# A change to a kernel

A Trainium2 kernel in Tile. Each change is traced through the code before it is run; then its result is given, and at the end why.

## The inputs

From the reference program:

~~~python
kernel_name = 'mk_prb_d1_jaxref_r4_1b7da6'
~~~

The reference program's inputs, by name, type and shape:

~~~text
L0_attn_hidden_states: float32 [1, 2048, 1024]
L0_attn_in_proj_w: float32 [10304, 1024]
L0_attn_conv_weight: float32 [6144, 4]
L0_attn_conv_bias: float32 [6144]
L0_attn_dt_bias: float32 [64]
L0_attn_A_log: float32 [64]
L0_attn_D: float32 [64]
L0_attn_norm_weight: float32 [4096]
L0_attn_out_proj_w: float32 [1024, 4096]
L0_ffn_W_base: float32 [1024, 1024]
L0_ffn_b_base: float32 [1024]
L0_ffn_W_router: float32 [8, 1024]
L0_ffn_A: float32 [8, 16, 1024]
L0_ffn_B: float32 [8, 1024, 16]
~~~

## The kernel

This version passes the check below. Parts that the changes do not touch are left out, as marked.

~~~python
from contextlib import ExitStack
import concourse.bass as bass
import concourse.tile as tile
from concourse import mybir
from concourse.masks import make_identity
from concourse._compat import with_exitstack
F32 = mybir.dt.float32
AF = mybir.ActivationFunctionType
ALU = mybir.AluOpType
AX = mybir.AxisListType
L = 2048
DM = 1024
H = 64
HP = 64
G = 8
HG = H // G
INNER = H * HP
NCT = 48
KW = 4
NE = 8
RANK = 16
SCALING = 2.0
EPS = 1e-5
P = 128
TS = 1024
NS = L // TS
TB = 512
Q = 128
NQ = TB // Q
KT = DM // P
KH = KT // 2
NW = 12
PRE = 5
POST = 2
NSM = H + NE + NE * RANK
# ... lines 36 to 53 left out
):
    nc = tc.nc
    dram = ctx.enter_context(tc.tile_pool(name="dram", bufs=1, space=bass.MemoryType.DRAM))
    const = ctx.enter_context(tc.tile_pool(name="const", bufs=1))
    op = ctx.enter_context(tc.tile_pool(name="op", bufs=1))
    wp = ctx.enter_context(tc.tile_pool(name="wp", bufs=NW))
    ev = ctx.enter_context(tc.tile_pool(name="ev", bufs=4))
    sums = ctx.enter_context(tc.tile_pool(name="sums", bufs=1))
    ps_proj = ctx.enter_context(tc.tile_pool(name="ps_proj", bufs=4, space=bass.MemoryType.PSUM))
    ps_one = ctx.enter_context(tc.tile_pool(name="ps_one", bufs=1, space=bass.MemoryType.PSUM))
    scan_ctx = ExitStack()
    p1 = scan_ctx.enter_context(tc.tile_pool(name="p1", bufs=1))
    p2 = scan_ctx.enter_context(tc.tile_pool(name="p2", bufs=2))
    def mm(*args, **kw):
        tc.keep_in_program_order(nc.tensor.matmul(*args, **kw))
    def transpose(out, in_):
        tc.keep_in_program_order(nc.tensor.transpose(out, in_, ident))
    ones = const.tile([P, P], F32, name="ones")
    nc.vector.memset(ones, 1.0)
    ident = const.tile([P, P], F32, name="ident")
    make_identity(nc, ident)
    eps = const.tile([P, 1], F32, name="eps")
    nc.vector.memset(eps, EPS)
    x_view = xT.rearrange("(k p) l -> p k l", p=P)
    piece_of = {}
    def load_piece(s, i, tag, pool):
        t = pool.tile([P, KT, 2, Q], F32, tag=tag, name=f"piece_{s}_{i}")
        if s == 0:
            for h in range(2):
                nc.sync.dma_start(
                    t[:, 4 * h : 4 * h + 4].rearrange("p k n q -> p k (n q)"),
                    x_view[:, 4 * h : 4 * h + 4, i * 2 * Q : (i + 1) * 2 * Q],
                )
        else:
            for n in range(2):
                at = s * TS + n * TB + i * Q
                nc.sync.dma_start(t[:, :, n, :], x_view[:, :, at : at + Q])
        piece_of[s, i] = t
    load_piece(0, 0, "rawx", p1)
    load_piece(0, 1, "sg", p1)
    load_piece(0, 2, "xg", p2)
    load_piece(0, 3, "xg", p2)
    wsm = p1.tile([P, KT, NSM], F32, name="wsm")
    nc.sync.dma_start(wsm, w_small)
    dtb = p1.tile([P, H], F32, name="dtb")
    nc.sync.dma_start(dtb, dt_bias.to_broadcast([P, H]))
    na = p1.tile([P, H], F32, name="na")
    nc.sync.dma_start(na, a_log.to_broadcast([P, H]))
    cw = p1.tile([P, NCT, KW], F32, name="cw")
    nc.sync.dma_start(cw, conv_w)
    cb = p1.tile([P, NCT], F32, name="cb")
    nc.sync.dma_start(cb, conv_b)
    dsk = p1.tile([P, INNER // P], F32, name="dsk")
    nc.sync.dma_start(dsk, d_skip)
    nw = p1.tile([P, INNER // P], F32, name="nw")
    nc.sync.dma_start(nw, norm_w)
    bb = const.tile([P, KT], F32, name="bb")
    nc.sync.dma_start(bb, b_base)
    ops_of = {}
    def op_tile(j, name):
        return op.tile([P, KH, TB], F32, tag=f"op{j}", name=name)
    ops_of["x", 0] = [op_tile(j, f"op_{j}_0") for j in range(7)]
    xop_d = [dram.tile([P, KH, TB], F32, tag=f"xop_{j}", name=f"xop_{j}") for j in range(7)]
    def load_ops(s):
        ops = [None] * 7
        for j in (0, 5, 4, 1, 6, 2, 3):
            ops[j] = op_tile(j, f"op_{j}_{s}")
            nc.sync.dma_start(ops[j], xop_d[j])
        ops_of["x", s] = ops
    def normal(part, by, alu, out=None):
        nc.vector.tensor_tensor(
            part if out is None else out, part,
            by.unsqueeze(1).to_broadcast([P, part.shape[1], 2 * Q]), alu,
        )
    def ln_first(i):
        flat = piece_of[0, i].rearrange("p k n q -> p k (n q)")
        bank = ("aux", "y", "e", "st")[i]
        ps = ps_one.tile([P, 2 * Q], F32, tag=bank, name=f"ps_mean_0_{i}")
        for k in range(KT):
            mm(ps, ones, flat[:, k, :], start=(k == 0), stop=(k == KT - 1))
        mean = p2.tile([P, 2 * Q], F32, tag="state", name=f"mean_0_{i}")
        nc.scalar.activation(mean, ps, AF.Copy, scale=1.0 / DM)
        sqs = []
        for h in range(2):
            normal(flat[:, 4 * h : 4 * h + 4, :], mean, ALU.subtract)
            for k in (4 * h, 4 * h + 2):
                sq = ev.tile([P, 2, 2 * Q], F32, tag="ev", name=f"lsq_0_{i}_{k}")
                nc.scalar.activation(sq, flat[:, k : k + 2, :], AF.Square)
                sqs.append(sq)
        yield
        ps = ps_one.tile([P, 2 * Q], F32, tag=bank, name=f"ps_var_0_{i}")
        for k in range(KT):
            mm(ps, ones, sqs[k // 2][:, k % 2, :], start=(k == 0), stop=(k == KT - 1))
        std = p1.tile([P, 2 * Q], F32, tag="xdd", name=f"std_0_{i}")
        nc.scalar.activation(std, ps, AF.Sqrt, bias=eps, scale=1.0 / DM)
        nc.vector.reciprocal(std, std)
        cols = slice((i % 2) * 2 * Q, (i % 2 + 1) * 2 * Q)
        for h, j in enumerate((0, 1) if i < 2 else (6, 2)):
            normal(flat[:, 4 * h : 4 * h + 4, :], std, ALU.mult, ops_of["x", 0][j][:, :, cols])
        yield
    def first_sums():
        b11, b21, b22, t4, t1, t2, b12 = ops_of["x", 0]
        nc.vector.tensor_tensor(t1, b12, b11, ALU.subtract)
        nc.vector.tensor_tensor(t2, b22, t1, ALU.subtract)
        nc.vector.tensor_tensor(t4, b21, t2, ALU.subtract)
        yield
        nc.vector.tensor_tensor(b12, b22, b12, ALU.subtract)
        yield
    def ln_next(s, i):
        t = piece_of[s, i]
        flat = t.rearrange("p k n q -> p k (n q)")
        def pairs_sum(parts):
            a, b = parts[0], parts[2]
            nc.vector.tensor_tensor(a, a, parts[1], ALU.add)
            nc.vector.tensor_tensor(b, b, parts[3], ALU.add)
            nc.vector.tensor_tensor(a, a, b, ALU.add)
            return a
        def over_channels(of, name):
            ps = ps_one.tile([P, 2 * Q], F32, tag="aux", name=f"ps_{name}_{s}_{i}")
            for k in range(2):
                mm(ps, ones, of[:, k, :], start=(k == 0), stop=(k == 1))
            return ps
        a, b = (
            ev.tile([P, 2, 2 * Q], F32, tag="ev", name=f"half_{s}_{i}_{j}") for j in range(2)
        )
        nc.vector.tensor_tensor(a, flat[:, 0:2, :], flat[:, 2:4, :], ALU.add)
        nc.vector.tensor_tensor(b, flat[:, 4:6, :], flat[:, 6:8, :], ALU.add)
        nc.vector.tensor_tensor(a, a, b, ALU.add)
        yield
        ps = over_channels(a, "mean")
        mean = p2.tile([P, 2 * Q], F32, tag="lnst", name=f"mean_{s}_{i}")
        nc.scalar.activation(mean, ps, AF.Copy, scale=1.0 / DM)
        yield
        sqs = []
        for h in range(2):
            normal(flat[:, 4 * h : 4 * h + 4, :], mean, ALU.subtract)
            for k in (4 * h, 4 * h + 2):
                sq = ev.tile([P, 2, 2 * Q], F32, tag="ev", name=f"lsq_{s}_{i}_{k}")
                nc.scalar.activation(sq, flat[:, k : k + 2, :], AF.Square)
                sqs.append(sq)
        sq = pairs_sum(sqs)
        yield
        ps = over_channels(sq, "var")
        std = p2.tile([P, 2 * Q], F32, tag="lnst", name=f"std_{s}_{i}")
        nc.scalar.activation(std, ps, AF.Sqrt, bias=eps, scale=1.0 / DM)
        nc.vector.reciprocal(std, std)
        for h in range(2):
            normal(flat[:, 4 * h : 4 * h + 4, :], std, ALU.mult)
        yield
        b11, b12 = t[:, 0:KH, 0, :], t[:, 0:KH, 1, :]
        b21, b22 = t[:, KH:KT, 0, :], t[:, KH:KT, 1, :]
        cols = slice(i * Q, (i + 1) * Q)
        t4, t1, t2, t3 = (
            ev.tile([P, KH, Q], F32, tag="ev", name=f"t_{s}_{i}_{j}") for j in range(4)
        )
        nc.vector.tensor_tensor(t1, b12, b11, ALU.subtract)
        nc.vector.tensor_tensor(t2, b22, t1, ALU.subtract)
        nc.vector.tensor_tensor(t4, b21, t2, ALU.subtract)
        nc.vector.tensor_tensor(t3, b22, b12, ALU.subtract)
        for j, src in enumerate((b11, b21, b22, t4, t1, t2, t3)):
            nc.sync.dma_start(xop_d[j][:, :, cols], src)
        yield
    dt_of, tot_of, decay_d = {}, {}, {}
    hw_d = dram.tile([P, L], F32, tag="hw_d", name="hw_d")
    def small_mm(ps, x_of):
        for k in range(KT):
            mm(ps, x_of(k), wsm[:, k, :], start=(k == 0), stop=(k == KT - 1))
    def small(s, i, chunks, sm, home):
        if s not in dt_of:
            dt_of[s] = p2.tile([P, 2 * NQ, H], F32, tag="dt", name=f"dt_{s}")
            tot_of[s] = p2.tile([P, 2 * NQ, H], F32, tag="tot", name=f"tot_{s}")
        nch = sm.shape[1]
        n = f"{s}_{i}"
        def tile(what, shape):
            pool, tag = home[what]
            return pool.tile(shape, F32, tag=tag, name=f"{what}_{n}")
        dt, u, u2, po = (tile(w, [P, nch, H]) for w in ("dtp", "u", "u2", "po"))
        nc.vector.tensor_tensor(
            dt, sm[:, :, 0:H], dtb.unsqueeze(1).to_broadcast([P, nch, H]), ALU.add
        )
        nc.vector.scalar_tensor_tensor(u, dt, -1.0, dt, ALU.mult, ALU.max)
        nc.scalar.activation(u, u, AF.Exp, scale=-1.0)
        nc.vector.tensor_scalar(dt, dt, 0.0, None, ALU.max)
        nc.vector.tensor_scalar(u2, u, 2.0, None, ALU.add)
        nc.vector.reciprocal(u2, u2)
        nc.vector.tensor_tensor(u, u, u2, ALU.mult)
        nc.vector.tensor_tensor(u2, u, u, ALU.mult)
        nc.vector.tensor_scalar(po, u2, 1.0 / 19.0, None, ALU.mult)
        for k in range(8, 0, -1):
            nc.vector.scalar_tensor_tensor(po, po, 1.0 / (2 * k + 1), u2, ALU.add, ALU.mult)
        nc.vector.scalar_tensor_tensor(po, po, 1.0, u, ALU.add, ALU.mult)
        dts = dt_of[s][:, chunks, :]
        nc.vector.scalar_tensor_tensor(dts, po, 2.0, dt, ALU.mult, ALU.add)
        at, ex = tile("at", [P, nch, H]), tile("ex", [P, nch, H])
        nc.vector.tensor_tensor(at, dts, na.unsqueeze(1).to_broadcast([P, nch, H]), ALU.mult)
        nc.scalar.activation(ex, at, AF.Exp)
        yield
        ps = ps_one.tile([P, nch, H], F32, tag="st", name=f"ps_tot_{n}")
        mm(
            ps.rearrange("p c h -> p (c h)"), ones, at.rearrange("p c h -> p (c h)"),
            start=True, stop=True,
# ... lines 255 to 257 left out
        for c0 in range(0, nch, NQ):
            m = min(NQ, nch - c0)
            ps = ps_one.tile([H, m, Q], F32, tag="aux", name=f"ps_da_{n}_{c0}")
# ... lines 261 to 269 left out
        da_d = dram.tile([nch, H, Q], F32, tag=f"da_d_{n}", name=f"da_d_{n}")
        nc.sync.dma_start(da_d.rearrange("c h t -> h c t"), da)
        run_d = dram.tile([nch, H, Q], F32, tag=f"run_d_{n}", name=f"run_d_{n}")
        nc.sync.dma_start(run_d.rearrange("c h t -> h c t"), run)
        for c, of in enumerate(range(2 * NQ)[chunks]):
# ... lines 275 to 278 left out
        def best(src, name):
            m = p1.tile([P, nch, 1], F32, tag=f"m_{name}", name=f"m_{name}_{n}")
            nc.vector.tensor_reduce(m, src, AX.X, ALU.max)
            oh = p1.tile([P, nch, NE], F32, tag=f"oh_{name}", name=f"oh_{name}_{n}")
            nc.vector.tensor_tensor(oh, src, m.to_broadcast([P, nch, NE]), ALU.is_equal)
            nc.vector.tensor_tensor(oh, oh, rank_b, ALU.mult)
            f = p1.tile([P, nch, 1], F32, tag="first", name=f"first_{name}_{n}")
            nc.vector.tensor_reduce(f, oh, AX.X, ALU.max)
            nc.vector.tensor_tensor(oh, oh, f.to_broadcast([P, nch, NE]), ALU.is_equal)
            return m, oh
        m1, oh1 = best(lg, "a")
        rest = p1.tile([P, nch, NE], F32, tag="rest", name=f"rest_{n}")
# ... lines 291 to 308 left out
        for c0 in range(0, nch, NQ):
            m = min(NQ, nch - c0)
            ps = ps_one.tile([P, m, Q], F32, tag="aux", name=f"ps_hw_{n}_{c0}")
# ... lines 312 to 318 left out
    def left_operands(key, quarters, fresh):
        q11, q12, q21, q22 = quarters
        t = {}
        def load(what, src):
            t[what] = wp.tile([P, KH, P], F32, tag="w", name=f"{what}_{key}")
            nc.sync.dma_start(t[what], src)
        def add(what, x, y, alu):
            t[what] = wp.tile([P, KH, P], F32, tag="w", name=f"{what}_{key}")
            nc.gpsimd.tensor_tensor(t[what], t[x], t[y], alu)
            d = dram.tile([P, KH, P], F32, tag=f"{what}_{key}", name=f"{what}_{key}_d")
            nc.sync.dma_start(d, t[what])
            kept[key, what] = d
# ... lines 331 to 347 left out
    def pair(key, name, quarters, ops, quarter, fresh, early=None):
        t = left_operands(key, quarters, fresh)
        ws = [t[i] for i in ("a11", "a12", "s4", "a22", "s1", "s2", "s3")]
        if early:
            early()
        yield
        ops = ops()
        pa, px, py = (
            ps_proj.tile([P, TB], F32, tag="proj", name=f"ps_{t}_{name}") for t in "axy"
        )
        def product(ps, i, first):
            for k in range(KH):
                mm(
                    ps, ws[i - 1][:, k, :], ops[i - 1][:, k, :],
                    start=(first and k == 0), stop=(k == KH - 1), skip_group_check=True,
                )
        def tmp(t):
            return sums.tile([P, TB], F32, tag=f"sum_{t}", name=f"{t}_{name}")
        product(pa, 1, True)
        s1 = tmp("s1")
        nc.scalar.copy(s1, pa)
        yield
        product(px, 6, True)
        s16 = tmp("s16")
        nc.vector.tensor_tensor(s16, px, s1, ALU.add)
        yield
        product(py, 5, True)
        s15 = tmp("s15")
        nc.vector.tensor_tensor(s15, py, s1, ALU.add)
        yield
        product(pa, 2, False)
        quarter(0, 0, pa, None)
        yield
        product(px, 7, False)
        quarter(1, 1, px, s15)
        yield
        product(py, 3, False)
        quarter(0, 1, py, s16)
        yield
        product(px, 4, False)
        quarter(1, 0, px, s1)
        yield
    def plain_pair(key, name, quarters, ops, quarter):
# ... lines 391 to 393 left out
        b11, b21, b22, _, _, _, b12 = ops()
        for n, (lo, hi) in enumerate(((b11, b21), (b12, b22))):
            for m in range(2):
                ps = ps_proj.tile([P, TB], F32, tag="proj", name=f"ps_p_{name}")
# ... lines 398 to 405 left out
    def stored(to, first_tile, s, func):
        def quarter(m, n, ps, add):
            e = ev.tile([P, TB], F32, tag="ev", name="ev")
            if add is None:
                nc.scalar.activation(e, ps, func)
            else:
                nc.vector.tensor_tensor(e, ps, add, ALU.add)
                if func != AF.Copy:
                    nc.scalar.activation(e, e, func)
            at = s * TS + n * TB
            nc.sync.dma_start(to[:, first_tile + m, at : at + TB], e)
        return quarter
    raw_d = [dram.tile([P, 6, L], F32, tag=f"raw_{g}", name=f"raw_{g}") for g in range(G)]
    gate_d = [dram.tile([P, 4, L], F32, tag=f"gate_{g}", name=f"gate_{g}") for g in range(G)]
    y_d = [dram.tile([P, 4, L], F32, tag=f"y_{g}", name=f"y_{g}") for g in range(G)]
    base_d = dram.tile([P, KT, L], F32, tag="base", name="base_d")
    first_d = dram.tile([P, KT, L], F32, tag="first", name="first_d")
    def halves(w0, w1):
        return w0[:, 0:KH, :], w0[:, KH:KT, :], w1[:, 0:KH, :], w1[:, KH:KT, :]
    def out_quarters(kb, dp):
        w0, w1 = w_out[2 * kb, dp], w_out[2 * kb + 1, dp]
        return w0[:, 0], w1[:, 0], w0[:, 1], w1[:, 1]
    def ahead(pairs):
        prev = None
        for p in pairs:
            next(p)
            if prev is not None:
                yield from prev
            prev = p
        yield from prev
# ... lines 436 to 460 left out
        for dp in range(4):
# ... lines 462 to 465 left out
    def kb_ops(s, kb, pool, tag):
        b = [[None] * 2 for _ in range(2)]
        for k, n, j in ((0, 0, 0), (0, 1, 6), (1, 1, 2), (1, 0, 1)):
            b[k][n] = pool.tile([P, KH, TB], F32, tag=f"{tag}{j}", name=f"yop_{s}_{kb}_{j}")
            at = s * TS + n * TB
            nc.sync.dma_start(b[k][n], y_d[2 * kb + k][:, :, at : at + TB])
        t1, t2, t4 = (
            pool.tile([P, KH, TB], F32, tag=f"{tag}{j}", name=f"yop_{s}_{kb}_{j}")
            for j in (4, 5, 3)
        )
        nc.vector.tensor_tensor(t1, b[0][1], b[0][0], ALU.subtract)
        nc.vector.tensor_tensor(t2, b[1][1], t1, ALU.subtract)
        nc.vector.tensor_tensor(b[0][1], b[1][1], b[0][1], ALU.subtract)
        nc.vector.tensor_tensor(t4, b[1][0], t2, ALU.subtract)
        ops_of[s, kb] = [b[0][0], b[1][0], b[1][1], t4, t1, t2, b[0][1]]
    N_IN = NS * (5 * G + 4) + 4
    stream = ahead(in_pairs())
    done = 0
    def products(n, side):
        nonlocal done
        left = list(side)
        for i in range(n):
            next(stream)
            done += 1
            take = -(-len(left) // (n - i))
            for step in left[:take]:
                step()
            left = left[take:]
        for step in left:
            step()
    def steps(gen, n):
        return [lambda: next(gen, None) for _ in range(n)]
    xbc_of = {}
    raw_of = {}
    def load_raw(s, g, half):
        n = f"{s}_{g}_{half}"
        rx = p1.tile([P, 4, TB + KW - 1], F32, tag="rawx", name=f"rawx_{n}")
        rb = p1.tile([P, 2, TB + KW - 1], F32, tag="rawb", name=f"rawb_{n}")
        at = s * TS + half * TB
        if at == 0:
            nc.vector.memset(rx[:, :, 0 : KW - 1], 0.0)
            nc.vector.memset(rb[:, :, 0 : KW - 1], 0.0)
            nc.sync.dma_start(rb[:, :, KW - 1 :], raw_d[g][:, 4:6, 0:TB])
            nc.sync.dma_start(rx[:, :, KW - 1 :], raw_d[g][:, 0:4, 0:TB])
        else:
            src = raw_d[g][:, :, at - KW + 1 : at + TB]
            nc.sync.dma_start(rb, src[:, 4:6])
            nc.sync.dma_start(rx, src[:, 0:4])
        raw_of[s, g, half] = rx, rb
    def conv(s, g, half):
        rx, rb = raw_of.pop((s, g, half))
        n = f"{s}_{g}_{half}"
        xg = p2.tile([P, 4, TB], F32, tag="xg", name=f"xg_{n}")
        bc = p2.tile([P, 2, TB], F32, tag="bc", name=f"bc_{n}")
        xbc_of[s, g, half] = xg, bc
        for dst, raw, tis in (
            (bc, rb, (32 + g, 40 + g)), (xg, rx, [4 * g + j for j in range(4)]),
        ):
            for i, ti in enumerate(tis):
                nc.scalar.activation(
                    dst[:, i, :], raw[:, i, 0:TB], AF.Identity,
                    bias=cb[:, ti : ti + 1], scale=cw[:, ti, 0:1],
                )
            for i, ti in enumerate(tis):
                for k in range(1, KW):
                    nc.vector.scalar_tensor_tensor(
                        dst[:, i, :], raw[:, i, k : k + TB], cw[:, ti, k : k + 1],
                        dst[:, i, :], ALU.mult, ALU.add,
                    )
                if i % 2:
                    two = dst[:, i - 1 : i + 1, :]
                    nc.scalar.activation(two, two, AF.Silu)
                yield
    mid_of = {}
    decay_of = {}
    def load_decays(s, g, half, c):
        da_d, run_d = decay_d[s, half * NQ + c]
        n = f"{s}_{g}_{half}_{c}"
        dab = p2.tile([P, HG * Q], F32, tag="dab", name=f"dab_{n}")
        nc.sync.dma_start(
            dab,
            da_d[g * HG : (g + 1) * HG, :].rearrange("h t -> (h t)").unsqueeze(0)
            .to_broadcast([P, HG * Q]),
        )
        ecp = p2.tile([P, 4, Q], F32, tag="ecp", name=f"ecp_{n}")
        runs = run_d[g * HG : (g + 1) * HG, :].rearrange("(j a) t -> a j t", a=2)
        for a in range(2):
            nc.sync.dma_start(
                ecp[a * HP : (a + 1) * HP],
                runs[a].unsqueeze(0).to_broadcast([HP, 4, Q]),
            )
        decay_of[s, g, half, c] = dab.rearrange("p (h t) -> p h t", t=Q), ecp
    def scan_a(s, g, half, c):
        key = s, g, half, c
        n = f"{s}_{g}_{half}_{c}"
        dab, ecp = decay_of.pop(key)
        hs = slice(g * HG, (g + 1) * HG)
        cs = slice(c * Q, (c + 1) * Q)
        es = p1.tile([P, HG, Q], F32, tag="es", name=f"es_{n}")
        nc.vector.tensor_tensor_scan(
            es.rearrange("p h t -> p (h t)"), dab.rearrange("p h t -> p (h t)"), here, 0.0,
            ALU.mult, ALU.add,
        )
        yield
        xg, bc = xbc_of[s, g, half]
        psm = ps_one.tile([P, 2, Q], F32, tag="aux", name=f"ps_cb_{n}")
        mm(psm[:, 0, :], bc[:, 0, cs], bc[:, 1, cs], start=True, stop=True)
        transpose(psm[:, 1, :], bc[:, 0, cs])
        cbm = p2.tile([P, Q], F32, tag="cbm", name=f"cbm_{n}")
        nc.scalar.copy(cbm, psm[:, 0, :])
        bt = p2.tile([P, Q], F32, tag="bt", name=f"bt_{n}")
        nc.scalar.copy(bt, psm[:, 1, :])
        ms = dab
        nc.vector.tensor_tensor(
            ms, es, cbm.unsqueeze(1).to_broadcast([P, HG, Q]), ALU.mult
        )
        yield
        pst = ps_one.tile([P, 4, Q], F32, tag="aux", name=f"ps_xt_{n}")
        for j in range(4):
            transpose(pst[:, j, :], xg[:, j, cs])
        xdt = p2.tile([P, HG, HP], F32, tag="xdt", name=f"xdt_{n}")
        nc.vector.tensor_tensor(
            xdt, pst.rearrange("p j (a q) -> p (j a) q", q=HP),
            dt_of[s][:, half * NQ + c, hs].unsqueeze(2).to_broadcast([P, HG, HP]), ALU.mult,
        )
        xdd = p1.tile([P, HG, HP], F32, tag="xdd", name=f"xdd_{n}")
        nc.gpsimd.tensor_tensor(
            xdd, xdt, es[:, :, Q - 1 : Q].to_broadcast([P, HG, HP]), ALU.mult
        )
        mid_of[key] = ms, ecp, bt, xdt, xdd
        yield
    y_of = {}
    state_of = {}
    def scan_b(s, g, half, c):
        xg, bc = xbc_of[s, g, half]
        ms, ecp, bt, xdt, xdd = mid_of.pop((s, g, half, c))
        n = f"{s}_{g}_{half}_{c}"
        hs = slice(g * HG, (g + 1) * HG)
        cs = slice(c * Q, (c + 1) * Q)
        begins, ends = half == 0 and c == 0, half == 1 and c == NQ - 1
        first = s == 0 and begins
        last = s == NS - 1 and ends
        if c == 0:
            y_of[s, g, half] = p1.tile([P, 4, TB], F32, tag="y", name=f"y_{n}")
        if begins:
            state_of[g] = p2.tile([P, HG * HP], F32, tag="state", name=f"state_{s}_{g}")
# ... lines 612 to 615 left out
        psy = ps_one.tile([P, 4, Q], F32, tag="y", name=f"ps_y_{n}")
        pse = None if first else ps_one.tile([P, 4, Q], F32, tag="e", name=f"ps_e_{n}")
        for h in range(HG):
            a, j = h % 2, h // 2
            o = slice(a * HP, (a + 1) * HP)
            mm(psy[o, j, :], xdt[:, h, :], ms[:, h, :], start=True, stop=True)
        if not first:
            for h in range(HG):
                a, j = h % 2, h // 2
                o = slice(a * HP, (a + 1) * HP)
                mm(
                    pse[o, j, :], sv[:, h * HP : (h + 1) * HP], bc[:, 1, cs],
                    start=True, stop=True,
                )
        if first:
            nc.vector.tensor_copy(y[:, :, cs], psy)
        else:
            nc.vector.tensor_tensor(ecp, ecp, pse, ALU.mult)
            nc.vector.tensor_tensor(y[:, :, cs], ecp, psy, ALU.add)
        if last:
            return
        pss = ps_one.tile([P, HG * HP], F32, tag="st", name=f"ps_st_{n}")
        mm(pss, bt, xdd.rearrange("p h q -> p (h q)"), start=True, stop=True)
        if first:
            nc.scalar.copy(sv, pss)
        else:
            s3 = sv.rearrange("p (h q) -> p h q", q=HP)
            nc.gpsimd.tensor_tensor(
                s3, s3,
                tot_of[s][:, half * NQ + c, hs].unsqueeze(2).to_broadcast([P, HG, HP]),
                ALU.mult,
            )
            nc.vector.tensor_tensor(sv, sv, pss, ALU.add)
        if ends:
            kept["state", g] = dram.tile([P, HG * HP], F32, tag=f"st_{g}", name=f"st_{g}")
            nc.sync.dma_start(kept["state", g], sv)
    sg_of = {}
    def load_gate(s, g, half):
        sg = p1.tile([P, 4, TB], F32, tag="sg", name=f"sg_{s}_{g}_{half}")
        at = s * TS + half * TB
        nc.sync.dma_start(sg, gate_d[g][:, :, at : at + TB])
        sg_of[s, g, half] = sg
    norm_of = {}
    def norm_squares(s, g, half):
        y, xg = y_of[s, g, half], xbc_of[s, g, half][0]
        for j in range(4):
            nc.vector.scalar_tensor_tensor(
                xg[:, j, :], xg[:, j, :], dsk[:, 4 * g + j : 4 * g + j + 1], y[:, j, :],
                ALU.mult, ALU.add,
            )
            if j % 2:
# ... lines 667 to 671 left out
    def norm_mean(s, g, half):
        y = y_of[s, g, half]
        ps = ps_one.tile([P, TB], F32, tag="aux", name=f"ps_nv_{s}_{g}_{half}")
        mm(ps, ones, y[:, 0, :], start=True, stop=True)
        std = p1.tile([P, TB], F32, tag="rms", name=f"rms_{s}_{g}_{half}")
        nc.scalar.activation(std, ps, AF.Sqrt, bias=eps, scale=1.0 / (4 * P))
        norm_of[s, g, half] = std
    def norm_gate(s, g, half):
        xg, std = xbc_of[s, g, half][0], norm_of[s, g, half]
        nc.vector.reciprocal(std, std)
        yield
        nc.vector.tensor_tensor(xg, xg, sg_of[s, g, half], ALU.mult)
        yield
        for j in range(4):
            nc.vector.scalar_tensor_tensor(
                xg[:, j, :], xg[:, j, :], nw[:, 4 * g + j : 4 * g + j + 1], std,
                ALU.mult, ALU.mult,
            )
            if j % 2:
                at = s * TS + half * TB
                nc.sync.dma_start(
                    y_d[g][:, j - 1 : j + 1, at : at + TB], xg[:, j - 1 : j + 1, :]
                )
                yield
    here = p1.tile([P, HG * Q], F32, name="here")
    for h in range(HG):
        nc.gpsimd.tensor_copy(here[:, h * Q : (h + 1) * Q], ident)
    zero = p1.tile([H, Q], F32, name="zero")
    nc.gpsimd.memset(zero, 0.0)
    rank = p1.tile([P, NE], F32, name="rank")
    for e in range(NE):
        nc.gpsimd.memset(rank[:, e : e + 1], float(NE - e))
    nc.scalar.activation(na, na, AF.Exp)
    nc.vector.tensor_scalar(na, na, -1.0, None, ALU.mult)
    lns = [ln_first(i) for i in range(NQ)]
    sm0 = p1.tile([P, 2 * NQ, NSM], F32, tag="y", name="sm_0")
    def small_first(i):
        for c in range(2 * i, 2 * i + 2):
            ps = ps_one.tile(
                [P, NSM], F32, tag=("y", "e", "st", "aux")[c % 4], name=f"ps_sm_0_{c}"
            )
            lo, hi = (0, 1) if i < 2 else (6, 2)
            cols = slice((c % NQ) * Q, (c % NQ + 1) * Q)
            small_mm(ps, lambda k: ops_of["x", 0][hi if k >= KH else lo][:, k % KH, cols])
            nc.scalar.copy(sm0[:, c, :], ps)
    next(lns[0])
    next(lns[1])
    next(lns[0])
    next(lns[2])
    next(lns[1])
    small_first(0)
    next(lns[3])
    next(lns[2])
    small_first(1)
    next(stream)
    next(lns[3])
    next(stream)
    small_first(2)
    small_first(3)
    op_sums = first_sums()
    next(op_sums)
    next(stream)
    next(stream)
    next(op_sums)
    home = {
        "dtp": (p2, "xdt"), "u": (p2, "ecp"), "u2": (p2, "ecp"), "po": (p2, "xdt"),
        "at": (p2, "ecp"), "ex": (p1, "xdd"), "da": (p1, "es"), "run": (p2, "dab"),
        "hw": (p2, "bc"),
    }
    later = small(0, 0, slice(0, 2 * NQ), sm0, home)
    next(later)
    blank = [lambda: None]
    one = lambda: next(later, None)
    products(14, blank * 7 + [one, one, one] + blank * 2 + [one] + blank)
    blocks = [(s, g, h) for s in range(NS) for g in range(G) for h in range(2)]
    load_raw(*blocks[0])
    load_decays(*blocks[0], 0)
    products(14, steps(conv(*blocks[0]), 7))
    load_decays(*blocks[0], 1)
    for _ in scan_a(*blocks[0], 0):
        pass
    done = 7 * PRE
    n_slots = len(blocks) * NQ
    total = 7 * (N_IN - POST)
    slot = 0
    first_of_last = n_slots - 3 * NQ
    plan = [
        (0, 7 * PRE), (n_slots // 2 - NQ, 7 * (5 * G + 4 + 3) + 2),
        (first_of_last, 7 * (NS * 5 * G + 4 - 2) + 2), (n_slots, total),
    ]
    def target(slot):
        for (s0, p0), (s1, p1_) in zip(plan, plan[1:]):
            if slot <= s1:
                return p0 + (p1_ - p0) * (slot - s0) // (s1 - s0)
    home = {w: (p1, w) for w in ("dtp", "u", "u2", "po", "at", "ex", "da", "run")}
    home["hw"] = p1, "da"
    ln = rest = iter(())
    for b, blk in enumerate(blocks):
        s, g, half = blk
        prev = blocks[b - 1] if b else None
        nxt = blocks[b + 1] if b + 1 < len(blocks) else None
        this = (1, g - 2) if s == 0 and 2 <= g < 2 + NQ else None
        piece, after = (this, None) if half == 0 else (None, this)
        for c in range(NQ):
            slot += 1
            n = target(slot) - done
            follow = (*blk, c + 1) if c + 1 < NQ else (*nxt, 0) if nxt else None
            second = (*blk, c + 2) if c + 2 < NQ else (*nxt, c + 2 - NQ) if nxt else None
            side = []
            if c == 0 and after:
                next(ln)
            if c == 1 and after:
                next(ln)
            if c == (1 if after else 0) and nxt:
                side += [lambda: load_raw(*nxt)]
            if c in (1, 2) and nxt:
                if c == 1:
                    conv_steps = conv(*nxt)
                side += steps(conv_steps, 4)
            if c == 2:
                side += [lambda: load_gate(*blk)]
            if c == 3 and piece:
                load_piece(*piece, "rawx", p1)
                ln = ln_next(*piece)
            if c == 1 and after:
                sm = p1.tile([P, 2, NSM], F32, tag="sm", name=f"sm_{after[0]}_{after[1]}")
                ps = ps_one.tile([P, 2, NSM], F32, tag="aux", name=f"ps_sm_{after[1]}")
                for h in range(2):
                    small_mm(ps[:, h, :], lambda k: piece_of[after][:, k, h, :])
                nc.scalar.copy(sm, ps)
                rest = small(*after, slice(after[1], 2 * NQ, NQ), sm, home)
                side += steps(rest, 1)
            if c in (2, 3) and after:
                next(rest)
                side += steps(rest, 2)
            a = scan_a(*follow) if follow else iter(())
            parts = [side[i * len(side) // n : (i + 1) * len(side) // n] for i in range(n)]
            products(1, parts[0])
            if c == 0 and prev:
                norm_mean(*prev)
            scan_b(*blk, c)
            if second:
                load_decays(*second)
            next(a, None)
            if c == 0 and prev:
                out = norm_gate(*prev)
                parts[1:4] = [[*p, lambda: next(out, None)] for p in parts[1:4]]
                parts[3] += [lambda: next(out, None)] * 2
            if c == NQ - 1:
                sq = norm_squares(*blk)
                parts[1] += steps(sq, 2)
                parts[2] += steps(sq, 1)
            products(1, parts[1])
            if c == 0 and after:
                next(ln)
            products(1, parts[2])
            next(a, None)
            products(1, parts[3])
            next(a, None)
            if c == NQ - 1 and piece:
                next(ln)
            for i in range(4, n):
                products(1, parts[i])
            if c == NQ - 1 and piece:
                next(ln)
    norm_mean(*blocks[-1])
    for _ in norm_gate(*blocks[-1]):
        pass
    for _ in stream:
        pass
    scan_ctx.close()
    oo = ctx.enter_context(tc.tile_pool(name="oo", bufs=1))
    po = ctx.enter_context(tc.tile_pool(name="po", bufs=2))
    pacc = ctx.enter_context(tc.tile_pool(name="pacc", bufs=9))
    acc_of = {}
    hw_of = {}
    def load_acc(s, dp):
        cols = slice(s * TS, (s + 1) * TS)
        if dp == 0:
            hw_of[s] = oo.tile([P, TS], F32, tag="hwT", name=f"hwT_{s}")
            nc.sync.dma_start(hw_of[s], hw_d[:, cols])
        lob = po.tile([P, 2, P], F32, tag="lob", name=f"lob_{s}_{dp}")
        nc.sync.dma_start(
            lob, lora_b[:, 2 * dp * P : (2 * dp + 2) * P].rearrange("p (m o) -> p m o", m=2)
        )
        accs = []
        for m in range(2):
            d = 2 * dp + m
            acc = pacc.tile([P, TS], F32, tag="acc", name=f"acc_{s}_{d}")
            accs.append(acc)
            nc.sync.dma_start(acc, x_view[:, d, cols])
            for src in (base_d, first_d)[: 2 - s]:
                part = po.tile([P, TS], F32, tag="part", name=f"part_{s}_{d}")
                nc.sync.dma_start(part, src[:, d, cols])
                nc.vector.tensor_tensor(acc, acc, part, ALU.add)
        acc_of[s, dp] = accs, lob
    def add_lora(s, dp):
        accs, lob = acc_of[s, dp]
        for m in range(2):
            d = 2 * dp + m
            for n in range(2):
                bank = ("y", "e", "st", "aux")[2 * m + n]
                ps = ps_one.tile([P, TB], F32, tag=bank, name=f"ps_lora_{s}_{d}_{n}")
                half = slice(n * TB, (n + 1) * TB)
                mm(ps, lob[:, m, :], hw_of[s][:, half], start=True, stop=True)
                nc.vector.scalar_tensor_tensor(
                    accs[m][:, half], ps, bb[:, d : d + 1], accs[m][:, half],
                    ALU.add, ALU.add,
                )
    todo = [(s, kb) for s in range(NS) for kb in range(G // 2) if (s, kb) != (0, 0)]
    def out_pairs():
        for i, (s, kb) in enumerate(todo):
            if i == 0:
                kb_ops(s, kb, oo, "yo")
            begins = i == 0 or todo[i - 1][0] != s
            for dp in range(4):
                def quarter(m, n, ps, add, s=s, kb=kb, dp=dp, begins=begins):
                    if begins and m + n == 0:
                        add_lora(s, dp)
                    to = acc_of[s, dp][0][m][:, n * TB : (n + 1) * TB]
                    nc.vector.tensor_tensor(to, to, ps, ALU.add)
                    if add is not None:
                        nc.vector.tensor_tensor(to, to, add, ALU.add)
                    if kb == G // 2 - 1:
                        at = s * TS + n * TB
                        row = (2 * dp + m) * P
                        nc.sync.dma_start(outT[row : row + P, at : at + TB], to)
                if dp == 1 and i + 1 < len(todo):
                    kb_ops(*todo[i + 1], *((op, "op") if i % 2 == 0 else (oo, "yo")))
                yield pair(
                    f"o{kb}_{dp}", f"o_{s}_{kb}_{dp}", out_quarters(kb, dp),
                    lambda s=s, kb=kb: ops_of[s, kb],
                    quarter, s == 0,
                    (lambda s=s, dp=dp: load_acc(s, dp)) if begins else None,
                )
    for _ in ahead(out_pairs()):
        pass
def kernel(**inputs):
    import numpy as np
    import concourse.bacc as bacc
    from concourse.bass_utils import run_bass_kernel_spmd
    v = {k.split("_", 2)[2] if k.startswith("L0_attn_") else k[3:]: np.asarray(a) for k, a in inputs.items()}
    def out_major(w):
        o, i = w.shape
        return w.reshape(o // P, P, i // P, P).transpose(0, 3, 2, 1)
    w_in = v["in_proj_w"]
    n_big = INNER + NCT * P
    small = np.concatenate(
        [w_in[n_big:], v["ffn_W_router"], v["ffn_A"].reshape(NE * RANK, DM)], axis=0
    )
    arrays = {
        "xT": v["hidden_states"][0].T,
        "w_in": out_major(w_in[:n_big]),
        "w_small": small.reshape(NSM, KT, P).transpose(2, 1, 0),
        "conv_w": v["conv_weight"].reshape(NCT, P, KW).transpose(1, 0, 2),
        "conv_b": v["conv_bias"].reshape(NCT, P).T,
        "dt_bias": v["dt_bias"].reshape(1, H),
        "a_log": v["A_log"].reshape(1, H),
        "d_skip": np.repeat(v["D"], HP).reshape(INNER // P, P).T,
        "norm_w": v["norm_weight"].reshape(INNER // P, P).T,
        "w_out": v["out_proj_w"].reshape(4, 2, P, G, 4, P).transpose(3, 0, 5, 1, 4, 2),
        "w_base": out_major(v["ffn_W_base"]),
        "b_base": v["ffn_b_base"].reshape(KT, P).T,
        "lora_b": v["ffn_B"].transpose(0, 2, 1).reshape(NE * RANK, DM),
    }
    arrays = {f"in_{k}_dram": np.ascontiguousarray(a) for k, a in arrays.items()}
    nc = bacc.Bacc("TRN2", target_bir_lowering=False, num_devices=1)
    args = [
        nc.dram_tensor(k, a.shape, mybir.dt.from_np(a.dtype), kind="ExternalInput").ap()
        for k, a in arrays.items()
    ]
    args.append(nc.dram_tensor("out_0_dram", (DM, L), F32, kind="ExternalOutput").ap())
    with tile.TileContext(nc) as tc:
        mamba_lora_kernel(tc, *args)
    r = run_bass_kernel_spmd(nc, [arrays], core_ids=[0])
    return np.ascontiguousarray(np.asarray(r.results[0]["out_0_dram"]).T)[None]
~~~

## The check

Each version is built for the chip and then run in the instruction-level simulator with its race detector on. The run must end, and the outputs must be finite and agree with the reference within bounds. A version can fail by a data race, a semaphore race, a deadlock, NaN or inf, wrong values, a read of memory that it has not written, or a refusal by the build. The simulator fills memory that was never written with NaN and refuses most reads of bytes that still belong to an earlier tile. Tile gives a tile its slot at its first write; tiles of one tag take their slots in the order in which the code first writes them, while other ready work may be reordered; a deadlock over slots is found when the kernel is built. The race detector takes semaphore waits and drains, with what follows from them, as order. Queue order serves between TensorE's matmuls and transposes, except in the row-tile case below; on another engine it does not order a compute instruction's write after an earlier compute instruction's read, whatever the distance. It also counts as data races, when nothing orders them, two engines on one PSUM bank and 32-partition quadrant, reads included; two matmuls from different row tiles of one tiling mode into one bank and quadrant; and two Pool instructions in which different Q7 cores both read or both write the same 16 partitions, the cores being counted from each operand's start partition. A wait on an engine's compute instruction covers its earlier compute instructions. Most reads of SBUF or PSUM bytes last written under another tensor's name are refused, padding included.

## Change 1, to the kernel above

~~~diff
--- before.py
+++ after.py
@@ -125,12 +125,33 @@
             part if out is None else out, part,
             by.unsqueeze(1).to_broadcast([P, part.shape[1], 2 * Q]), alu,
         )
+    def pairs_sum(parts):
+        a, b = parts[0], parts[2]
+        nc.vector.tensor_tensor(a, a, parts[1], ALU.add)
+        nc.vector.tensor_tensor(b, b, parts[3], ALU.add)
+        nc.vector.tensor_tensor(a, a, b, ALU.add)
+        return [a[:, 0, :], a[:, 1, :]]
+    def halved(flat, name):
+        a, b = (
+            ev.tile([P, 2, 2 * Q], F32, tag="ev", name=f"half_{name}_{j}") for j in range(2)
+        )
+        nc.vector.tensor_tensor(a, flat[:, 0:2, :], flat[:, 2:4, :], ALU.add)
+        nc.vector.tensor_tensor(b, flat[:, 4:6, :], flat[:, 6:8, :], ALU.add)
+        nc.vector.tensor_tensor(a, a, b, ALU.add)
+        return [a[:, 0, :], a[:, 1, :]]
+    def over_channels(of, bank, name):
+        ps = ps_one.tile([P, 2 * Q], F32, tag=bank, name=f"ps_{name}")
+        for k, part in enumerate(of):
+            mm(ps, ones, part, start=(k == 0), stop=(k == len(of) - 1))
+        return ps
     def ln_first(i):
         flat = piece_of[0, i].rearrange("p k n q -> p k (n q)")
         bank = ("aux", "y", "e", "st")[i]
-        ps = ps_one.tile([P, 2 * Q], F32, tag=bank, name=f"ps_mean_0_{i}")
-        for k in range(KT):
-            mm(ps, ones, flat[:, k, :], start=(k == 0), stop=(k == KT - 1))
+        if i < 2:
+            of = [flat[:, k, :] for k in range(KT)]
+        else:
+            of = halved(flat, f"0_{i}")
+        ps = over_channels(of, bank, f"mean_0_{i}")
         mean = p2.tile([P, 2 * Q], F32, tag="state", name=f"mean_0_{i}")
         nc.scalar.activation(mean, ps, AF.Copy, scale=1.0 / DM)
         sqs = []
@@ -140,10 +161,12 @@
                 sq = ev.tile([P, 2, 2 * Q], F32, tag="ev", name=f"lsq_0_{i}_{k}")
                 nc.scalar.activation(sq, flat[:, k : k + 2, :], AF.Square)
                 sqs.append(sq)
-        yield
-        ps = ps_one.tile([P, 2 * Q], F32, tag=bank, name=f"ps_var_0_{i}")
-        for k in range(KT):
-            mm(ps, ones, sqs[k // 2][:, k % 2, :], start=(k == 0), stop=(k == KT - 1))
+        if i < 2:
+            of = [sqs[k // 2][:, k % 2, :] for k in range(KT)]
+        else:
+            of = pairs_sum(sqs)
+        yield
+        ps = over_channels(of, bank, f"var_0_{i}")
         std = p1.tile([P, 2 * Q], F32, tag="xdd", name=f"std_0_{i}")
         nc.scalar.activation(std, ps, AF.Sqrt, bias=eps, scale=1.0 / DM)
         nc.vector.reciprocal(std, std)
@@ -162,25 +185,9 @@
     def ln_next(s, i):
         t = piece_of[s, i]
         flat = t.rearrange("p k n q -> p k (n q)")
-        def pairs_sum(parts):
-            a, b = parts[0], parts[2]
-            nc.vector.tensor_tensor(a, a, parts[1], ALU.add)
-            nc.vector.tensor_tensor(b, b, parts[3], ALU.add)
-            nc.vector.tensor_tensor(a, a, b, ALU.add)
-            return a
-        def over_channels(of, name):
-            ps = ps_one.tile([P, 2 * Q], F32, tag="aux", name=f"ps_{name}_{s}_{i}")
-            for k in range(2):
-                mm(ps, ones, of[:, k, :], start=(k == 0), stop=(k == 1))
-            return ps
-        a, b = (
-            ev.tile([P, 2, 2 * Q], F32, tag="ev", name=f"half_{s}_{i}_{j}") for j in range(2)
-        )
-        nc.vector.tensor_tensor(a, flat[:, 0:2, :], flat[:, 2:4, :], ALU.add)
-        nc.vector.tensor_tensor(b, flat[:, 4:6, :], flat[:, 6:8, :], ALU.add)
-        nc.vector.tensor_tensor(a, a, b, ALU.add)
-        yield
-        ps = over_channels(a, "mean")
+        of = halved(flat, f"{s}_{i}")
+        yield
+        ps = over_channels(of, "st", f"mean_{s}_{i}")
         mean = p2.tile([P, 2 * Q], F32, tag="lnst", name=f"mean_{s}_{i}")
         nc.scalar.activation(mean, ps, AF.Copy, scale=1.0 / DM)
         yield
@@ -191,9 +198,9 @@
                 sq = ev.tile([P, 2, 2 * Q], F32, tag="ev", name=f"lsq_{s}_{i}_{k}")
                 nc.scalar.activation(sq, flat[:, k : k + 2, :], AF.Square)
                 sqs.append(sq)
-        sq = pairs_sum(sqs)
-        yield
-        ps = over_channels(sq, "var")
+        of = pairs_sum(sqs)
+        yield
+        ps = over_channels(of, "st", f"var_{s}_{i}")
         std = p2.tile([P, 2 * Q], F32, tag="lnst", name=f"std_{s}_{i}")
         nc.scalar.activation(std, ps, AF.Sqrt, bias=eps, scale=1.0 / DM)
         nc.vector.reciprocal(std, std)
@@ -584,10 +591,13 @@
         for j in range(4):
             transpose(pst[:, j, :], xg[:, j, cs])
         xdt = p2.tile([P, HG, HP], F32, tag="xdt", name=f"xdt_{n}")
-        nc.vector.tensor_tensor(
-            xdt, pst.rearrange("p j (a q) -> p (j a) q", q=HP),
-            dt_of[s][:, half * NQ + c, hs].unsqueeze(2).to_broadcast([P, HG, HP]), ALU.mult,
-        )
+        x_t = pst.rearrange("p j (a q) -> p (j a) q", q=HP)
+        for h in range(HG):
+            at = g * HG + h
+            nc.scalar.activation(
+                xdt[:, h, :], x_t[:, h, :], AF.Copy,
+                scale=dt_of[s][:, half * NQ + c, at : at + 1],
+            )
         xdd = p1.tile([P, HG, HP], F32, tag="xdd", name=f"xdd_{n}")
         nc.gpsimd.tensor_tensor(
             xdd, xdt, es[:, :, Q - 1 : Q].to_broadcast([P, HG, HP]), ALU.mult
@@ -770,40 +780,33 @@
         s, g, half = blk
         prev = blocks[b - 1] if b else None
         nxt = blocks[b + 1] if b + 1 < len(blocks) else None
-        this = (1, g - 2) if s == 0 and 2 <= g < 2 + NQ else None
-        piece, after = (this, None) if half == 0 else (None, this)
+        i, stage = divmod(b - 2, 3)
+        piece, after = (1, i), stage
+        if not (s == 0 and 0 <= i < NQ):
+            piece = after = None
         for c in range(NQ):
             slot += 1
             n = target(slot) - done
             follow = (*blk, c + 1) if c + 1 < NQ else (*nxt, 0) if nxt else None
             second = (*blk, c + 2) if c + 2 < NQ else (*nxt, c + 2 - NQ) if nxt else None
             side = []
-            if c == 0 and after:
+            if c == 0 and nxt:
+                side += [lambda: load_raw(*nxt)]
+            if after == 0 and c == 1:
+                load_piece(*piece, "sg", p1)
+                ln = ln_next(*piece)
+            if after == 0 and c == 2:
                 next(ln)
-            if c == 1 and after:
-                next(ln)
-            if c == (1 if after else 0) and nxt:
-                side += [lambda: load_raw(*nxt)]
+            if after == 0 and c == 3:
+                side += steps(ln, 1)
+            if after == 1 and c in (0, 2, 3):
+                side += steps(rest, 1)
             if c in (1, 2) and nxt:
                 if c == 1:
                     conv_steps = conv(*nxt)
                 side += steps(conv_steps, 4)
-            if c == 2:
+            if c == 2 and after != 0:
                 side += [lambda: load_gate(*blk)]
-            if c == 3 and piece:
-                load_piece(*piece, "rawx", p1)
-                ln = ln_next(*piece)
-            if c == 1 and after:
-                sm = p1.tile([P, 2, NSM], F32, tag="sm", name=f"sm_{after[0]}_{after[1]}")
-                ps = ps_one.tile([P, 2, NSM], F32, tag="aux", name=f"ps_sm_{after[1]}")
-                for h in range(2):
-                    small_mm(ps[:, h, :], lambda k: piece_of[after][:, k, h, :])
-                nc.scalar.copy(sm, ps)
-                rest = small(*after, slice(after[1], 2 * NQ, NQ), sm, home)
-                side += steps(rest, 1)
-            if c in (2, 3) and after:
-                next(rest)
-                side += steps(rest, 2)
             a = scan_a(*follow) if follow else iter(())
             parts = [side[i * len(side) // n : (i + 1) * len(side) // n] for i in range(n)]
             products(1, parts[0])
@@ -822,18 +825,26 @@
                 parts[1] += steps(sq, 2)
                 parts[2] += steps(sq, 1)
             products(1, parts[1])
-            if c == 0 and after:
-                next(ln)
             products(1, parts[2])
             next(a, None)
             products(1, parts[3])
             next(a, None)
-            if c == NQ - 1 and piece:
+            if after == 0 and c in (1, 2):
                 next(ln)
             for i in range(4, n):
                 products(1, parts[i])
-            if c == NQ - 1 and piece:
+            if after == 0 and c == 1:
                 next(ln)
+            if after == 0 and c == 3:
+                sm = p1.tile([P, 2, NSM], F32, tag="sm", name=f"sm_{piece[0]}_{piece[1]}")
+                ps = ps_one.tile([P, 2, NSM], F32, tag="st", name=f"ps_sm_{piece[1]}")
+                for h in range(2):
+                    small_mm(ps[:, h, :], lambda k: piece_of[piece][:, k, h, :])
+                nc.scalar.copy(sm, ps)
+                rest = small(*piece, slice(piece[1], 2 * NQ, NQ), sm, home)
+                load_gate(*blk)
+            if (after, c) in ((1, 1), (2, 0)):
+                next(rest)
     norm_mean(*blocks[-1])
     for _ in norm_gate(*blocks[-1]):
         pass
@@ -860,11 +871,21 @@
             acc = pacc.tile([P, TS], F32, tag="acc", name=f"acc_{s}_{d}")
             accs.append(acc)
             nc.sync.dma_start(acc, x_view[:, d, cols])
-            for src in (base_d, first_d)[: 2 - s]:
-                part = po.tile([P, TS], F32, tag="part", name=f"part_{s}_{d}")
-                nc.sync.dma_start(part, src[:, d, cols])
-                nc.vector.tensor_tensor(acc, acc, part, ALU.add)
         acc_of[s, dp] = accs, lob
+    def add_part(s, dp, src, name):
+        for m in range(2):
+            d = 2 * dp + m
+            acc = acc_of[s, dp][0][m]
+            part = po.tile([P, TS], F32, tag="part", name=f"part_{name}_{s}_{d}")
+            nc.sync.dma_start(part, src[:, d, s * TS : (s + 1) * TS])
+            nc.vector.tensor_tensor(acc, acc, part, ALU.add)
+    def early(i, s, kb, dp):
+        if (s, kb) in firsts:
+            load_acc(s, dp)
+        elif todo[i - 1] in firsts:
+            add_part(s, dp, base_d, "base")
+        elif s == 0 and todo[i - 2] in firsts:
+            add_part(s, dp, first_d, "first")
     def add_lora(s, dp):
         accs, lob = acc_of[s, dp]
         for m in range(2):
@@ -878,12 +899,13 @@
                     accs[m][:, half], ps, bb[:, d : d + 1], accs[m][:, half],
                     ALU.add, ALU.add,
                 )
-    todo = [(s, kb) for s in range(NS) for kb in range(G // 2) if (s, kb) != (0, 0)]
+    todo = [(s, kb) for s in (1, 0) for kb in range(G // 2) if (s, kb) != (0, 0)]
+    firsts = [(1, 0), (0, 1)]
     def out_pairs():
         for i, (s, kb) in enumerate(todo):
             if i == 0:
                 kb_ops(s, kb, oo, "yo")
-            begins = i == 0 or todo[i - 1][0] != s
+            begins = (s, kb) in firsts
             for dp in range(4):
                 def quarter(m, n, ps, add, s=s, kb=kb, dp=dp, begins=begins):
                     if begins and m + n == 0:
@@ -901,8 +923,8 @@
                 yield pair(
                     f"o{kb}_{dp}", f"o_{s}_{kb}_{dp}", out_quarters(kb, dp),
                     lambda s=s, kb=kb: ops_of[s, kb],
-                    quarter, s == 0,
-                    (lambda s=s, dp=dp: load_acc(s, dp)) if begins else None,
+                    quarter, s == 1 and kb > 0,
+                    lambda i=i, s=s, kb=kb, dp=dp: early(i, s, kb, dp),
                 )
     for _ in ahead(out_pairs()):
         pass
~~~

### Trace

1. The diff, in order.
- `pairs_sum`, `halved` and `over_channels` become shared helpers. `halved` takes two tiles of tag "ev" (pool `ev`, bufs=4).
- `ln_first`: for i >= 2 the mean comes from `halved` and the variance from `pairs_sum(sqs)`, two matmuls each. For i < 2 it keeps eight. Banks are aux, y, e, st.
- `ln_next`: same sums, PSUM tag "st" instead of "aux".
- `scan_a`: `xdt` is written by eight ScalarE Copy activations with a [P,1] scale from `dt_of`.
- Block loop: pieces use tag "sg" at b = 2, 5, 8, 11. The gate load moves to the end of c=3 there, and `rest` is spread over the next two blocks.
- Output phase: `todo` runs s=1 first, `load_acc` is split into `add_part` calls, and the `fresh` flag changes.

2. `ln_first`, shapes. `flat` is [P, 8, 256]. `flat[:, 0:2, :]` is [P,2,256], as are `a` and `b`. a = (k0+k2)+(k4+k6) and (k1+k3)+(k5+k7), so two matmuls with `ones` sum all eight channel groups. `pairs_sum` adds sqs 0..3 in pairs and gives the full sum of squares. Each operand is SBUF fp32 on VectorE, and the output of 256 fp32 is 1 KiB of one bank. The arithmetic is right.

3. `ln_first`, slots. Does the new `halved` fit the order of the calls? The calling lines are unchanged: `next(lns[0])`, `next(lns[1])`, `next(lns[0])`, `next(lns[2])`, `next(lns[1])`, `small_first(0)`. First writes of tag "ev" in code order:
- lns[0] first step: four sq tiles (all 4 slots).
- lns[1] first step: four sq tiles, needing all four of piece 0's tiles freed.
- lns[2] first step: `half_0_2_0`, `half_0_2_1`, then four sq tiles.
No other ev tile is taken before: `next(stream)` comes later.

4. TensorE order. `mm` wraps each matmul in `tc.keep_in_program_order(...)`. The program order is mean_0 (8), mean_1 (8), var_0 (8), mean_2 (2), var_1 (8), and so on. The first trips: mean_0 reads `flat` only. sq of piece 0 takes slots 0..3. mean_1 reads `flat` only and needs no ev slot. var_0 reads piece 0's sq tiles and frees all four. sq of piece 1 then takes the four slots.

5. Next trip: mean_2. `over_channels(of, bank, ...)` with `of = halved(flat, "0_2")` makes `mm(ps, ones, a[:, 0, :])`, so mean_2 needs `half_0_2_0`, whose first write needs an ev slot. All four hold piece 1's sq tiles. Who reads those last? For i = 1 < 2, `of = [sqs[k // 2][:, k % 2, :] for k in range(KT)]`, and the reads are the var_1 matmuls after the yield, in the second `next(lns[1])`. That stands after `next(lns[2])`, so var_1 follows mean_2 in the kept order.

6. The cycle: var_1 waits behind mean_2 on TensorE; mean_2 waits for `half_0_2_0`; that waits for an ev slot; every ev slot waits for var_1. Could the half tiles go ahead of piece 1's squares? Tiles of one tag are first written in code order, so no. Could two slots be free? bufs=4 and piece 1 takes four tiles, each read by var_1 alone among its final readers (sqs[0]..sqs[3], k = 0..7), so none frees early. Could var_1 overtake? The wrapper on `mm` pins it. In the version before, mean_2 read `flat[:, k, :]` directly and took no ev slot, so only its squares waited, and those do not gate var_1. The cycle is new with this hunk.

7. Remaining places. `ln_next`: it is created at c=1, with steps 1 and 2 in c=1, steps 3 and 4 in c=2, step 5 in c=3. `small_mm` reads the piece before `load_gate(*blk)` takes tag "sg", and the former gate was read by `norm_gate(*prev)` in c=0. Sizes agree: 2048 floats in both. The "st" PSUM tiles are each consumed in the step that makes them; `ps_sm` is 400 floats, 1600 bytes, one bank.

8. `rest`: calls at b+1 c = 0, 1, 2, 3 and b+2 c = 0, five in all; `later` for s=0 also gets five. `small` is partly left out, so its yields are not seen. The last falls at b=13, ahead of `load_decays` for block 16 at b=15. The last `xop_d` writes come at slot 48, where done is about 35 + 296*48/60 = 271, below about 301, where pair 44 would be asked for; `in_pairs` is left out.

9. `scan_a`: ScalarE reads PSUM `pst`, writes SBUF `xdt`, with scale [P,1] fp32 in SBUF. The Trainium skill's ScalarE page allows per-partition pointer scales, and the column `at = g*HG + h` matches `hs`. Values are unchanged.

10. Output phase: firsts are (1,0) and (0,1). Base is added at the following kb, and first_d for s=0 two places on, at (0,3). There `todo[i - 2]` is (0,1), so its term is added at `early` before the final quarters store. For s=1 only base is added, at (1,1), matching `[: 2 - s]`. `acc` has 9 buffers, 8 live per s. `fresh` is true for s=1, kb>0, and (1,0) relies on operands kept from the s=0, kb=0 pairs; `left_operands` is partly left out.

11. Weighing: the later hunks close as far as printed. The slot cycle of steps 3 to 6 exists on every schedule that keeps TensorE in program order, and lies near the kernel's start. It is expected to be met while the build allocates slots, before any value is computed: a deadlock over tag "ev" between mean_2 and var_1.

Verdict before the run: it deadlocks (chance of passing: 4 in 100).

### Result

The version deadlocked.

~~~text
DeadlockException: Deadlock detected!
Tile half_0_2_0_241 (needed by I-243, InstTensorTensor from kernel.py::138) is waiting for a slot of tag 'ev' of pool 'ev' (bufs=4); all of that tag's slots are held by lsq_0_1_0_218, lsq_0_1_2_220, lsq_0_1_4_223, lsq_0_1_6_225.
Tile a21_x0_2_528 (needed by I-529, InstDMACopy from kernel.py::331) is waiting for a slot of tag 'w' of pool 'wp' (bufs=12); all of that tag's slots are held by a11_x0_0_349, a11_x0_1_373, a11_x0_2_526, a12_x0_0_363, a12_x0_1_387, a21_x0_0_351, a22_x0_0_353, a22_x0_1_377, s1_x0_1_379, s2_x0_1_383, s3_x0_1_389, s4_x0_1_393.
If the tiles on a line above must be live at the same time, raise bufs= for their tag or give some of them another tag.
  line 966, in kernel: with tile.TileContext(nc) as tc:
~~~

## Trying a fix

Step 6 found it: half_0_2_0 (I-243) waits for an 'ev' slot, bufs=4, held by lsq_0_1_0 to lsq_0_1_6, which only var_1, kept behind mean_2, frees. The 'wp' line follows likely from the stalled TensorE. A repair must put var_1 before mean_2.

~~~diff
--- before.py
+++ after.py
@@ -728,6 +728,6 @@
     next(lns[1])
     next(lns[0])
+    next(lns[1])
     next(lns[2])
-    next(lns[1])
     small_first(0)
     next(lns[3])
~~~

With the two calls exchanged, var_1 frees all four slots before mean_2 needs its halves. Piece 3 still starts before var_2, but pairs_sum frees three of piece 2's four squares on VectorE alone, so mean_3 gets its two halves and var_2 follows. No tile is added. The remaining risk is a fault that the deadlock hid: the left-out yields of small, in_pairs reading xop_d, or the reordered output phase. Chance of passing: 85 in 100.

The patched version passed the check.

The run confirms that exchanging the two calls clears the deadlock, and the "w" line went with it; the patched version was not run on a chip. The patch cures the fault for the check and keeps every hunk, though none was tested alone. It gives up placing mean_2 ahead of var_1. "A repair must put var_1 before mean_2" is too strong: a separate tag for the halves would also break the circle.

## Why change 1 failed

The rule comes from Tile's slots and the kernel's own wrapper: a tile that feeds a matmul in the kept order cannot wait for a slot whose last reader is a later matmul of that order. Before the change mean_2 read `flat`. The squares of piece 2 waited for slots then too, but var_1 did not depend on them, so nothing closed the circle.

On a chip. The build stops while the instructions are being ordered, so no program exists and nothing reaches a chip.

The trace in hindsight. The verdict before the run was right, and so was its cause. Steps 3 to 6 decided it: the count of "ev" slots, the call order, and the kept TensorE order.

Recounted, these hold: 400 floats and 1600 bytes for `ps_sm`, 2048 floats for tag "sg", slot 48 with done at about 271, and five calls for `rest` and for `later`.

The trace did not foresee the `w` line. Steps 8 and 10 leaned on left-out parts (`small`, `in_pairs`, `left_operands`). The failing build stopped too early to test them; the patched version keeps the change's lines there, and its pass settles them for the check.

To carry over. When a matmul kept in program order gains an operand from a rotating tag, list who holds that tag's slots at that point and check that enough of them are freed without a matmul later in the same kept order.
